# A change to a kernel

A Trainium2 kernel in raw Bass. Each change is traced through the code before it is run; then its result is given, and at the end why.

## The inputs

From the reference program:

~~~python
kernel_name = 'mk_conv_seq_d1_conv_nhwc64_d2a6d4'
_drawn_inputs = setup_inputs
def setup_inputs(seed: int = 0):
    np.random.seed(seed)
    _w = jnp.asarray
    def _rec_inputs():
        import jax
        import jax.numpy as jnp
        _gk = jax.random.key(seed)
        x = -7.109e-05 + 0.9999 * jax.random.normal(jax.random.fold_in(_gk, 1), (64, 128, 128, 64), jnp.float32)
        return x
    x = _rec_inputs()
    def _L0_conv_setup():
        import jax, jax.numpy as jnp
        import numpy as np
        B, H, W, C = (64, 128, 128, 64)
        BN_EPS = 0.001
        key = jax.random.key(seed)
        ks = jax.random.split(key, 12)
        u = lambda k, shape: jax.random.uniform(k, shape, jnp.float32, -0.05, 0.05)
        return {'x': jax.random.normal(ks[0], (B, H, W, C), jnp.float32), 'gamma': jnp.ones((C,), jnp.float32), 'beta': jnp.zeros((C,), jnp.float32), 'moving_mean': jax.random.normal(ks[1], (C,), jnp.float32) * 0.1, 'moving_var': jnp.ones((C,), jnp.float32) + jax.random.uniform(ks[2], (C,), jnp.float32) * 0.1, 'Wq': u(ks[3], (C, C)), 'bq': jnp.zeros((C,), jnp.float32), 'Wk': u(ks[4], (C, C)), 'bk': jnp.zeros((C,), jnp.float32), 'Wv': u(ks[5], (C, C)), 'bv': jnp.zeros((C,), jnp.float32), 'Wo': u(ks[6], (C, C)), 'bo': jnp.zeros((C,), jnp.float32)}
    _L0_conv_all = _L0_conv_setup()
    _L0_conv_in = {k: v for k, v in _L0_conv_all.items() if k in ('gamma', 'beta', 'moving_mean', 'moving_var', 'Wq', 'bq', 'Wk', 'bk', 'Wv', 'bv', 'Wo', 'bo', )}
    del _L0_conv_all
    return {
        "x": x,
        "L0_conv_gamma": _L0_conv_in["gamma"],
        "L0_conv_beta": _L0_conv_in["beta"],
        "L0_conv_moving_mean": _L0_conv_in["moving_mean"],
        "L0_conv_moving_var": _L0_conv_in["moving_var"],
        "L0_conv_Wq": _L0_conv_in["Wq"],
        "L0_conv_bq": _L0_conv_in["bq"],
        "L0_conv_Wk": _L0_conv_in["Wk"],
        "L0_conv_bk": _L0_conv_in["bk"],
        "L0_conv_Wv": _L0_conv_in["Wv"],
        "L0_conv_bv": _L0_conv_in["bv"],
        "L0_conv_Wo": _L0_conv_in["Wo"],
        "L0_conv_bo": _L0_conv_in["bo"],
    }
def setup_inputs(seed=0):
    import zlib
    import numpy as np
    out = dict(_drawn_inputs(seed))
    spreads = {'L0_conv_gamma': (1.0, 0.2),
     'L0_conv_beta': (0.0, 0.1),
     'L0_conv_bq': (0.0, 0.8),
     'L0_conv_bk': (0.0, 0.8),
     'L0_conv_bv': (0.0, 0.348),
     'L0_conv_bo': (0.0, 0.1)}
    factors = {'L0_conv_moving_var': 4.037, 'L0_conv_Wq': 8.0, 'L0_conv_Wk': 8.0, 'L0_conv_Wv': 7.619}
    for name, (base, spread) in spreads.items():
        noise = np.random.default_rng([zlib.crc32(name.encode()), seed]).standard_normal(out[name].shape)
        drawn = base * np.exp(spread * noise) if base else spread * noise
        out[name] = jnp.asarray(drawn.astype(out[name].dtype))
    for name, factor in factors.items():
        out[name] = (out[name] * factor).astype(out[name].dtype)
    return out
~~~

## The kernel

This version passes the check below. Parts that the changes do not touch are left out, as marked.

~~~python
from contextlib import ExitStack
import concourse.bass as bass
from concourse import mybir
F32 = mybir.dt.float32
ALU = mybir.AluOpType
ACT = mybir.ActivationFunctionType
AX_X = mybir.AxisListType.X
BN_EPS = 0.001
GROUP = 8
BODY = 8
SEMS = 4
DMA_INC = 16
def build(nc: bass.Bass, x, gamma, beta, mean, var, wq, bq, wk, bk, wv, bv, wo, bo, out):
    B, H, W, C = x.shape
    PAIRS = GROUP // 2
    HALF = GROUP // 2
    N = B * H // GROUP
    SCALE = float(C) ** -0.5
    assert W == 128 and 2 * C == 128 and N % BODY == 0 and N >= 4 * BODY
    x_groups = x.rearrange("b h w c -> (b h) w c").rearrange("(g s) w c -> g w s c", s=GROUP)
    x_blocks = x.rearrange("b h w c -> (b h) w c").rearrange("(g h k) (b t) (a c) -> g h a t (k b) c", h=2, k=GROUP // 2, t=32, c=32)
    out_groups = out.rearrange("b h w c -> (b h) w c").rearrange("(g s) w c -> g w s c", s=GROUP)
    with ExitStack() as ctx:
        def sb(name, shape, dtype=F32):
            return ctx.enter_context(nc.sbuf_tensor(name, shape, dtype))
        def psum(name, shape=(128, 512)):
            return ctx.enter_context(nc.psum_tensor(name, list(shape), F32))
        def sem(name):
            return ctx.enter_context(nc.semaphore(name))
        def sem_ring(name, size=SEMS):
            return [sem(f"{name}{i}") for i in range(size)]
        x_in = sb("x_in", [128, 8, GROUP, C])
        x_quads = sb("x_quads", [128, 8, PAIRS, W])
        xT = sb("xT", [128, 8, PAIRS, W])
# ... lines 35 to 37 left out
        row_stat = sb("row_stat", [128, 4, GROUP, 3])
        neg_top = sb("neg_top", [128, 4, GROUP])
        probs = sb("probs", [128, 4, GROUP, W])
        prob_sum = sb("prob_sum", [128, 4, GROUP])
        probsT = sb("probsT", [128, 2, GROUP, W])
        uT = sb("uT", [128, 2, PAIRS, W])
        inv_sum = sb("inv_sum", [128, 4, GROUP])
        attn = sb("attn", [128, 4, GROUP, C])
        y = sb("y", [128, 4, GROUP, C])
        NEG_MAX, NEG_CONST, ROW_CONST = 0, 1, 2
        ident = sb("ident", [128, 128])
# ... lines 49 to 54 left out
        w_fold = sb("w_fold", [C, 3, C])
        w_foldT = sb("w_foldT", [C, 3, 2, C])
# ... lines 57 to 63 left out
        col_tmp = sb("col_tmp", [C, 3])
        exp_first = sb("exp_first", [C, 1])
        row_tmp = sb("row_tmp", [128, 3, C])
        g_ps, probsT_ps = (psum(n) for n in ("g_ps", "probsT_ps"))
        uo_ps = [psum(f"uo_ps{i}") for i in range(2)]
        score_ps = [psum(f"score_ps{i}", (128, 2, 512)) for i in range(2)]
        x_loaded = sem_ring("x_loaded", 8)
        quads_loaded = sem_ring("quads_loaded", 8)
        y_stored = sem_ring("y_stored")
        g_made = sem_ring("g_made")
        scores_made = sem_ring("scores_made")
        probsT_a_made = sem_ring("probsT_a_made")
        probsT_b_made = sem_ring("probsT_b_made")
        u_made = sem_ring("u_made")
        o_made = sem_ring("o_made")
        xT_kept = sem_ring("xT_kept")
        g_kept = sem_ring("g_kept")
        u_kept = sem_ring("u_kept")
# ... lines 82 to 86 left out
        neg_top_a_found = sem_ring("neg_top_a_found")
        neg_top_b_found = sem_ring("neg_top_b_found")
        const_found = sem_ring("const_found")
        probs_a_found = sem_ring("probs_a_found")
        probs_b_found = sem_ring("probs_b_found")
        probsT_a_kept = sem_ring("probsT_a_kept")
        probsT_b_kept = sem_ring("probsT_b_kept")
        sum_inverted = sem_ring("sum_inverted")
        attn_kept = sem_ring("attn_kept")
        o_scaled = sem_ring("o_scaled")
# ... lines 97 to 104 left out
        COL_VAR, ROW_VAR, FOLDED, TRANSPOSED, BIASED, WIDE, DVE_READY = 1, 2, 23, 24, 25, 26, 34
        PARAM_DMAS = 4 + 4 + 5 + 3
        POOL_CONSTS = 3
        class Turn:
            def __init__(self, eng, r):
                self.eng, self.r, self.values = eng, r, {}
# ... lines 111 to 118 left out
        def uses(r, n):
            return count(r, n, SEMS, 1)
        def dma_uses(r, n):
            return count(r, n, SEMS, DMA_INC)
        def quad_uses(r, n):
            return count(r, n, 8, 4 * DMA_INC)
        def load_uses(r, n):
            return count(r, n, 8, DMA_INC)
        def group(r, n):
            return (r if isinstance(r, int) else r.r) * BODY + n
        def parts(n):
            return n % SEMS
        probsT_rows = probsT_ps[:].rearrange("p (s w) -> p s w", s=HALF)
        block = ctx.enter_context(nc.Block())
        def pipeline(eng, step):
            for t in range(-4, BODY):
                step(0, t, True)
            with eng.Fori(2, N // BODY - 1) as r:
                turn = Turn(eng, r)
                for t in range(BODY // 2):
                    step(turn, t, False)
            for t in range(BODY // 2 + 4):
                step(N // BODY - 1, t, True)
        def vector_adds(n):
            return n % 4 == 3
        def exists(r, n, peeled):
            return not peeled or 0 <= group(r, n) < N
        @block.sync
        def _(sp):
            for i, w in enumerate((wq, wk, wv, wo)):
                sp.dma_start(w_raw[:, i, :], w).then_inc(params_loaded, DMA_INC)
            sp.dma_start(norm_row[:, 4, :], bo.rearrange("(o c) -> o c", o=1).broadcast_to([128, C])).then_inc(params_loaded, DMA_INC)
            for i, v in enumerate((bq, bk, bv)):
                sp.dma_start(bias_col[:, i:i + 1], v.rearrange("(c o) -> c o", o=1)).then_inc(params_loaded, DMA_INC)
            def load(r, n, peeled):
                if not exists(r, n, peeled):
                    return
                if exists(r, n - 8, peeled):
                    sp.wait_ge(u_made[parts(n)], uses(r, n - 8))
                    sp.wait_ge(x_weighed[parts(n)], uses(r, n - 8))
                sp.dma_start(x_in[:, n % 8, :, :], x_groups[group(r, n)]).then_inc(x_loaded[n % 8], DMA_INC)
            def load_quads(r, n, peeled):
                if not exists(r, n, peeled):
                    return
                s = n % 8
                if exists(r, n - 8, peeled):
                    sp.wait_ge(xT_kept[parts(n | 1)], uses(r, (n - 8) | 1))
                for h in range(2):
                    for a in range(2):
                        q = 32 * (2 * h + a)
                        sp.dma_start(x_quads[q:q + 32, s].rearrange("p k (b c) -> p (k b) c", c=32),
                                     x_blocks[group(r, n), h, a]).then_inc(quads_loaded[s], DMA_INC)
            def store(r, n, peeled):
                if not exists(r, n, peeled):
                    return
                sp.wait_ge(y_found[parts(n)], uses(r, n))
                sp.dma_start(out_groups[group(r, n)], y[:, parts(n), :, :]).then_inc(y_stored[parts(n)], DMA_INC)
            def step(r, t, peeled):
                store(r, 2 * t - 6, peeled)
                load_quads(r, 2 * t + 8, peeled)
                load(r, 2 * t + 4, peeled)
                load(r, 2 * t + 5, peeled)
                store(r, 2 * t - 5, peeled)
                load_quads(r, 2 * t + 9, peeled)
            for t in range(2):
                for n in (2 * t, 2 * t + 1):
                    load_quads(0, n, True)
                for n in (2 * t, 2 * t + 1):
                    load(0, n, True)
            for n in range(4, 8):
                load_quads(0, n, True)
            for t in range(BODY):
                step(0, t, True)
            with sp.Fori(2, N // BODY - 2) as r:
                turn = Turn(sp, r)
                for t in range(BODY // 2):
                    step(turn, t, False)
            for t in range(BODY // 2):
                step(N // BODY - 2, t, True)
            for t in range(BODY // 2 + 4):
                step(N // BODY - 1, t, True)
            for s in y_stored:
                sp.wait_ge(s, DMA_INC * (N // SEMS))
        @block.gpsimd
        def _(pool):
            nc.gpsimd.memset(ident[:], 0.0).then_inc(pool_const, 1)
            nc.gpsimd.memset(w_g[:], 0.0).then_inc(pool_const, 1)
            nc.gpsimd.memset(w_o[:], 0.0).then_inc(pool_const, 1)
            pool.wait_ge(pool_const, POOL_CONSTS)
            nc.gpsimd.affine_select(out=ident[:], in_=ident[:], compare_op=ALU.not_equal, fill=1.0, base=0,
                                    pattern=[[-1, 128]], channel_multiplier=1).then_inc(pool_const, 1)
            weights_b = row_weights[:, None, :, :].broadcast_to([128, GROUP, 2, C])
            bias_b = out_bias[:, None, :].broadcast_to([128, GROUP, C])
            pool.wait_ge(dve_setup, DVE_READY)
            def weigh(r, n, peeled):
                if not exists(r, n, peeled):
                    return
                s = parts(n)
                pool.wait_ge(x_loaded[n % 8], load_uses(r, n))
                if exists(r, n - 4, peeled):
                    pool.wait_ge(const_found[parts(n | 1)], uses(r, (n - 4) | 1))
                    pool.wait_ge(x_scaled[s], uses(r, n - 4))
                nc.gpsimd.tensor_tensor(x_weighted[:, n % 4, :, 0:2 * C].rearrange("p s (h c) -> p s h c", h=2),
                                        x_in[:, n % 8, :, None, :].broadcast_to([128, GROUP, 2, C]),
                                        weights_b, ALU.mult).then_inc(x_weighed[s], 1)
            def add_bias(r, n, peeled):
                if not exists(r, n, peeled):
                    return
                s = parts(n)
                pool.wait_ge(x_weighed[s], uses(r, n))
                if exists(r, n - 8, peeled):
                    pool.wait_ge(y_found[s], uses(r, n - 8))
                nc.gpsimd.tensor_tensor(x_scaled_rows[:, n % 8], x_weighted[:, n % 4, :, 0:C], bias_b,
                                        ALU.add).then_inc(x_scaled[s], 1)
            def add_x(r, n, peeled):
                if not exists(r, n, peeled):
                    return
                s = parts(n)
                pool.wait_ge(attn_kept[s], uses(r, n))
                pool.wait_ge(x_scaled[s], uses(r, n))
                if exists(r, n - 4, peeled):
                    pool.wait_ge(y_stored[s], dma_uses(r, n - 4))
                nc.gpsimd.tensor_tensor(y[:, s], attn[:, s], x_scaled_rows[:, n % 8], ALU.add).then_inc(y_found[s], 1)
            def step(r, t, peeled):
                weigh(r, 2 * t + 2, peeled)
                weigh(r, 2 * t + 3, peeled)
                if vector_adds(2 * t - 5):
                    add_bias(r, 2 * t + 2, peeled)
                else:
                    add_x(r, 2 * t - 5, peeled)
                    add_bias(r, 2 * t + 2, peeled)
                add_bias(r, 2 * t + 3, peeled)
                add_x(r, 2 * t - 4, peeled)
            pipeline(pool, step)
        @block.scalar
        def _(act):
            for i, v in enumerate((gamma, beta, mean, var)):
                act.dma_start(norm_col[:, i:i + 1], v.rearrange("(c o) -> c o", o=1)).then_inc(params_loaded, DMA_INC)
                act.dma_start(norm_row[:, i, :], v.rearrange("(o c) -> o c", o=1).broadcast_to([128, C])).then_inc(params_loaded, DMA_INC)
            act.wait_ge(dve_setup, ROW_VAR)
            nc.scalar.activation(col_tmp[:, 1:2], col_tmp[:, 0:1], ACT.Sqrt).then_inc(act_setup, 1)
            nc.scalar.activation(row_tmp[:, 1, :], row_tmp[:, 0, :], ACT.Sqrt).then_inc(act_setup, 1)
            nc.scalar.activation(exp_first[:], norm_col[:, 3:4], ACT.Exp, scale=-1.0)
            def exponentials(r, n, peeled, rows):
                if not exists(r, n, peeled):
                    return
                s = parts(n)
                if 0 in rows:
                    act.wait_ge((neg_top_a_found if n % 2 == 0 else neg_top_found)[s], uses(r, n))
                    if exists(r, n - 4, peeled):
                        act.wait_ge(probsT_b_made[s], uses(r, n - 4))
                        act.wait_ge(sum_inverted[parts(n | 1)], uses(r, (n - 4) | 1))
                for q in rows:
                    if q == HALF and n % 2 == 0:
                        act.wait_ge(neg_top_b_found[s], uses(r, n))
                    last = nc.scalar.activation(probs[:, n % 4, q, :], score_ps[n % 2][:, q // PAIRS, q % PAIRS * W:(q % PAIRS + 1) * W],
                                                ACT.Exp, bias=neg_top[:, s, q:q + 1], accum_out=prob_sum[:, s, q:q + 1])
                    if q == HALF - 1:
                        last.then_inc(probs_a_found[s], 1)
                    if q == GROUP - 1:
                        last.then_inc(probs_b_found[s], 1)
            def keep_probsT(r, n, peeled, half):
                if not exists(r, n, peeled):
                    return
                s = parts(n)
                if half == 0:
                    act.wait_ge(probsT_a_made[s], uses(r, n))
                    if exists(r, n - 2, peeled):
                        act.wait_ge(u_made[parts(n - 2)], uses(r, n - 2))
                    nc.scalar.activation(probsT[:, n % 2, 0:HALF, :], probsT_rows, ACT.Copy).then_inc(probsT_a_kept[s], 1)
                else:
                    act.wait_ge(probsT_b_made[s], uses(r, n))
                    nc.scalar.activation(probsT[:, n % 2, HALF:GROUP, :], probsT_rows, ACT.Copy).then_inc(probsT_b_kept[s], 1)
            def keep_g(r, n, peeled):
                if not exists(r, n, peeled):
                    return
                s = parts(n)
                act.wait_ge(g_made[s], uses(r, n))
                if exists(r, n - 4, peeled):
                    act.wait_ge(scores_made[s], uses(r, n - 4))
                nc.scalar.activation(g[:, s].rearrange("p k w -> p (k w)"), g_ps[:],
                                     ACT.Identity, bias=g_bias[:, 0:1]).then_inc(g_kept[s], 1)
            def step(r, t, peeled):
                exponentials(r, 2 * t, peeled, range(0, 7))
                keep_probsT(r, 2 * t - 2, peeled, 0)
                exponentials(r, 2 * t, peeled, range(7, 8))
                keep_g(r, 2 * t + 2, peeled)
                exponentials(r, 2 * t + 1, peeled, range(0, 4))
                keep_g(r, 2 * t + 3, peeled)
                keep_probsT(r, 2 * t - 1, peeled, 0)
                exponentials(r, 2 * t + 1, peeled, range(4, 8))
                keep_probsT(r, 2 * t - 1, peeled, 1)
            pipeline(act, step)
        @block.vector
        def _(dve):
            done = [0]
            def chain(ins):
                done[0] += 1
                ins.then_inc(dve_setup, 1)
                dve.wait_ge(dve_setup, done[0])
# ... lines 319 to 344 left out
            chain(nc.vector.tensor_tensor(bias_fold[:], uo_ps[1][0:C, 0:3], bias_col[:], ALU.add))
            assert done[0] == FOLDED
            dve.wait_ge(pe_setup, 2)
            chain(nc.vector.tensor_copy(w_foldT[:], g_ps[0:C, 0:3 * 2 * C].rearrange("p (k h c) -> p k h c", k=3, h=2)))
            assert done[0] == TRANSPOSED
            chain(nc.vector.tensor_scalar(bias_fold[:, 0:1], bias_fold[:, 0:1], SCALE, None, ALU.mult))
            assert done[0] == BIASED
            chain(nc.vector.tensor_copy(bias_wide[:], bias_fold[:, :, None].broadcast_to([C, 3, 128])))
# ... lines 353 to 364 left out
            o_rows = [b[:].rearrange("p (s c) -> p s c", s=GROUP) for b in uo_ps]
            def scale(r, n, peeled):
                if not exists(r, n, peeled):
                    return
                s = parts(n)
                dve.wait_ge(sum_inverted[parts(n | 1)], uses(r, n | 1))
                dve.wait_ge(o_made[s], uses(r, n))
                if exists(r, n - 4, peeled):
                    dve.wait_ge(y_found[s], uses(r, n - 4))
                nc.vector.tensor_tensor(attn[:, s], o_rows[n % 2], inv_sum[:, s, :, None].broadcast_to([128, GROUP, C]),
                                        ALU.mult).then_inc(attn_kept[s], 1)
            def scale_in_place(r, n, peeled):
                if not exists(r, n, peeled):
                    return
                s = parts(n)
                dve.wait_ge(sum_inverted[s], uses(r, n))
                dve.wait_ge(o_made[s], uses(r, n))
                nc.vector.tensor_tensor(o_rows[n % 2], o_rows[n % 2], inv_sum[:, s, :, None].broadcast_to([128, GROUP, C]),
                                        ALU.mult).then_inc(o_scaled[s], 1)
            def add_in_place(r, n, peeled):
                if not exists(r, n, peeled):
                    return
                s = parts(n)
                dve.wait_ge(o_scaled[s], uses(r, n))
                dve.wait_ge(x_scaled[s], uses(r, n))
                if exists(r, n - 4, peeled):
                    dve.wait_ge(y_stored[s], dma_uses(r, n - 4))
                nc.vector.tensor_tensor(y[:, s], o_rows[n % 2], x_scaled_rows[:, n % 8], ALU.add).then_inc(y_found[s], 1)
            def invert_sums(r, n, peeled):
                if not exists(r, n, peeled):
                    return
                s = parts(n)
                dve.wait_ge(probs_b_found[s], uses(r, n))
                nc.vector.reciprocal(inv_sum[:, s - 1:s + 1, :], prob_sum[:, s - 1:s + 1, :]).then_inc(sum_inverted[s], 1)
            def find_max(r, n, peeled):
                if not exists(r, n, peeled):
                    return
                s = parts(n)
                dve.wait_ge(scores_made[s], uses(r, n))
                nc.vector.tensor_reduce(row_stat[:, s, :, NEG_MAX].rearrange("p (h k) -> p h k", h=2),
                                        score_ps[n % 2][:].rearrange("p h (k w) -> p h k w", k=PAIRS),
                                        AX_X, ALU.max, negate=True).then_inc(max_found[s], 1)
            def find_max_half(r, n, peeled, h):
                if not exists(r, n, peeled):
                    return
                s = parts(n)
                if h == 0:
                    dve.wait_ge(scores_made[s], uses(r, n))
                nc.vector.tensor_reduce(row_stat[:, s, h * HALF:(h + 1) * HALF, NEG_MAX],
                                        score_ps[n % 2][:, h, :].rearrange("p (k w) -> p k w", k=PAIRS),
                                        AX_X, ALU.max, negate=True).then_inc((max_a_found if h == 0 else max_b_found)[s], 1)
            def find_shift_half(r, n, peeled, h):
                if not exists(r, n, peeled):
                    return
                s = parts(n)
                dve.wait_ge((max_a_found if h == 0 else max_b_found)[s], uses(r, n))
                if h == 0:
                    dve.wait_ge(neg_const_found[parts(n | 1)], uses(r, n | 1))
                nc.vector.tensor_reduce(neg_top[:, s, h * HALF:(h + 1) * HALF],
                                        row_stat[:, s, h * HALF:(h + 1) * HALF, NEG_MAX:ROW_CONST + 1], AX_X,
                                        ALU.add).then_inc((neg_top_a_found if h == 0 else neg_top_b_found)[s], 1)
            def find_shift(r, n, peeled):
                if not exists(r, n, peeled):
                    return
                s = parts(n)
                dve.wait_ge(max_found[s], uses(r, n))
                dve.wait_ge(neg_const_found[parts(n | 1)], uses(r, n | 1))
                nc.vector.tensor_reduce(neg_top[:, s, :], row_stat[:, s, :, NEG_MAX:ROW_CONST + 1], AX_X,
                                        ALU.add).then_inc(neg_top_found[s], 1)
            def keep_u(r, n, peeled):
                if not exists(r, n, peeled):
                    return
                s = parts(n)
                dve.wait_ge(u_made[s], uses(r, n))
                if exists(r, n - 2, peeled):
                    dve.wait_ge(o_made[parts(n - 2)], uses(r, n - 2))
                nc.vector.tensor_copy(uT[:, n % 2], uo_ps[n % 2][:].rearrange("p (k w) -> p k w", k=PAIRS)) \
                    .then_inc(u_kept[s], 1)
            def find_const(r, n, peeled):
                if not exists(r, n, peeled):
                    return
                s = parts(n)
                dve.wait_ge(x_weighed[parts(n - 1)], uses(r, n - 1))
                dve.wait_ge(x_weighed[s], uses(r, n))
                nc.vector.tensor_reduce(row_stat[:, s - 1:s + 1, :, ROW_CONST], x_weighted[:, s - 1:s + 1, :, C:2 * C + 1],
                                        AX_X, ALU.add).then_inc(const_found[s], 1)
            def negate_const(r, n, peeled):
                if not exists(r, n, peeled):
                    return
                s = parts(n)
                dve.wait_ge(const_found[s], uses(r, n))
                nc.vector.tensor_reduce(row_stat[:, s - 1:s + 1, :, NEG_CONST], row_stat[:, s - 1:s + 1, :, ROW_CONST:ROW_CONST + 1],
                                        AX_X, ALU.add, negate=True).then_inc(neg_const_found[s], 1)
            def keep_probsT_b(r, n, peeled):
                if not exists(r, n, peeled):
                    return
                s = parts(n)
                dve.wait_ge(probsT_b_made[s], uses(r, n))
                if exists(r, n - 2, peeled):
                    dve.wait_ge(u_made[parts(n - 2)], uses(r, n - 2))
                nc.vector.tensor_copy(probsT[:, n % 2, HALF:GROUP, :], probsT_rows).then_inc(probsT_b_kept[s], 1)
            def transpose_x(r, n, peeled):
                if not exists(r, n, peeled):
                    return
                s = parts(n)
                dve.wait_ge(quads_loaded[(n - 1) % 8], quad_uses(r, n - 1))
                dve.wait_ge(quads_loaded[n % 8], quad_uses(r, n))
                if exists(r, n - 8, peeled):
                    dve.wait_ge(scores_made[s], uses(r, n - 8))
                nc.vector.transpose(xT[:, n % 8 - 1:n % 8 + 1].rearrange("p g k w -> p (g k w)"),
                                    x_quads[:, n % 8 - 1:n % 8 + 1].rearrange("p g k w -> p (g k w)")).then_inc(xT_kept[s], 1)
            def step(r, t, peeled):
                if vector_adds(2 * t - 5):
                    scale_in_place(r, 2 * t - 5, peeled)
                    invert_sums(r, 2 * t - 3, peeled)
                    negate_const(r, 2 * t + 1, peeled)
                    add_in_place(r, 2 * t - 5, peeled)
                else:
                    scale(r, 2 * t - 5, peeled)
                    invert_sums(r, 2 * t - 3, peeled)
                    negate_const(r, 2 * t + 1, peeled)
                for h in range(2):
                    find_max_half(r, 2 * t, peeled, h)
                    find_shift_half(r, 2 * t, peeled, h)
                find_max(r, 2 * t + 1, peeled)
                keep_u(r, 2 * t - 4, peeled)
                keep_u(r, 2 * t - 3, peeled)
                find_shift(r, 2 * t + 1, peeled)
                transpose_x(r, 2 * t + 7, peeled)
                keep_probsT_b(r, 2 * t - 2, peeled)
                find_const(r, 2 * t + 3, peeled)
                scale(r, 2 * t - 4, peeled)
            pipeline(dve, step)
        @block.tensor
        def _(pe):
            pe.wait_ge(dve_setup, FOLDED - 1)
            for i in range(3):
                last = nc.tensor.matmul(uo_ps[1][0:C, i:i + 1], w_raw[:, i, :], ab_col[:, 1:2], start=True, stop=True)
            last.then_inc(pe_setup, 1)
            pe.wait_ge(pool_const, POOL_CONSTS + 1)
            for i in range(3):
                for h in range(2):
                    last = nc.tensor.transpose(g_ps[0:C, (2 * i + h) * C:(2 * i + h + 1) * C], w_fold[:, i, :],
                                               ident[0:C, 0:C])
            last.then_inc(pe_setup, 1)
            pe.wait_ge(dve_setup, WIDE)
            wqT, wkT, wvT = (w_foldT[:, i].rearrange("p h c -> p (h c)") for i in range(3))
            for o, lhsT, rhs in ((0, wqT, w_foldT[:, 1, 0, :]),
# ... lines 513 to 517 left out
                last = nc.tensor.matmul(uo_ps[0][:, o:o + rhs.shape[1]], lhsT, rhs, start=True, stop=True)
            last.then_inc(pe_setup, 1)
            pe.wait_ge(dve_setup, DVE_READY)
            w_g_all = w_g[:].rearrange("p h c -> p (h c)")
            w_o_all = w_o[:].rearrange("p h c -> p (h c)")
            o_pairs = [b[:].rearrange("p (h k c) -> p h k c", h=2, k=PAIRS) for b in uo_ps]
            def scores(r, n, peeled):
                if not exists(r, n, peeled):
                    return
                s = parts(n)
                pe.wait_ge(g_kept[s], uses(r, n))
                if exists(r, n - 2, peeled):
                    pe.wait_ge(probs_b_found[parts(n - 2)], uses(r, n - 2))
                for k in range(PAIRS):
                    for h in range(2):
                        half = slice(h * C, (h + 1) * C)
                        last = nc.tensor.matmul(score_ps[n % 2][:, h, k * W:(k + 1) * W], g[half, s, k, :],
                                                xT[half, n % 8, k, :], start=True, stop=True)
                last.then_inc(scores_made[s], 1)
            def probs_times_x(r, n, peeled):
                if not exists(r, n, peeled):
                    return
                s = parts(n)
                pe.wait_ge(probsT_a_kept[s], uses(r, n))
                pe.wait_ge(probsT_b_kept[s], uses(r, n))
                if exists(r, n - 2, peeled):
                    if vector_adds(n - 2):
                        pe.wait_ge(y_found[parts(n - 2)], uses(r, n - 2))
                    else:
                        pe.wait_ge(attn_kept[parts(n - 2)], uses(r, n - 2))
                for k in range(PAIRS):
                    for h in range(2):
                        last = nc.tensor.matmul(uo_ps[n % 2][h * C:(h + 1) * C, k * W:(k + 1) * W], x_in[:, n % 8, PAIRS * h + k, :],
                                                probsT[:, n % 2, PAIRS * h + k, :], start=True, stop=True)
                last.then_inc(u_made[s], 1)
            def transpose_probs(r, n, peeled, half):
                if not exists(r, n, peeled):
                    return
                s = parts(n)
                if half == 0:
                    pe.wait_ge(probs_a_found[s], uses(r, n))
                    if exists(r, n - 1, peeled):
                        pe.wait_ge(probsT_b_kept[parts(n - 1)], uses(r, n - 1))
                else:
                    pe.wait_ge(probs_b_found[s], uses(r, n))
                    pe.wait_ge(probsT_a_kept[s], uses(r, n))
                for q in range(HALF):
                    last = nc.tensor.transpose(probsT_ps[:, q * W:(q + 1) * W], probs[:, n % 4, half * HALF + q, :], ident[:])
                last.then_inc((probsT_a_made if half == 0 else probsT_b_made)[s], 1)
            def project(r, n, peeled):
                if not exists(r, n, peeled):
                    return
                s = parts(n)
                pe.wait_ge(xT_kept[parts(n | 1)], uses(r, n | 1))
                if exists(r, n - 1, peeled):
                    pe.wait_ge(g_kept[parts(n - 1)], uses(r, n - 1))
                nc.tensor.matmul(g_ps[:], w_g_all, xT[:, n % 8].rearrange("p k w -> p (k w)"),
                                 start=True, stop=True).then_inc(g_made[s], 1)
            def output(r, n, peeled, pairs):
                if not exists(r, n, peeled):
                    return
                s = parts(n)
                if 0 in pairs:
                    pe.wait_ge(u_kept[s], uses(r, n))
                for k in pairs:
                    last = nc.tensor.matmul(o_pairs[n % 2][:, :, k, :], uT[:, n % 2, k, :], w_o_all, start=True, stop=True)
                if PAIRS - 1 in pairs:
                    last.then_inc(o_made[s], 1)
            def step(r, t, peeled):
                scores(r, 2 * t, peeled)
                scores(r, 2 * t + 1, peeled)
                probs_times_x(r, 2 * t - 4, peeled)
                probs_times_x(r, 2 * t - 3, peeled)
                transpose_probs(r, 2 * t - 2, peeled, 0)
                project(r, 2 * t + 2, peeled)
                output(r, 2 * t - 4, peeled, range(0, 1))
                transpose_probs(r, 2 * t - 2, peeled, 1)
                output(r, 2 * t - 4, peeled, range(1, PAIRS - 1))
                project(r, 2 * t + 3, peeled)
                transpose_probs(r, 2 * t - 1, peeled, 0)
                output(r, 2 * t - 4, peeled, range(PAIRS - 1, PAIRS))
                output(r, 2 * t - 3, peeled, range(PAIRS))
                transpose_probs(r, 2 * t - 1, peeled, 1)
            pipeline(pe, step)
_PARAMS = ["gamma", "beta", "moving_mean", "moving_var", "Wq", "bq", "Wk", "bk", "Wv", "bv", "Wo", "bo"]
def kernel(**inputs):
# ... lines 604 to 608 left out
    for name in ["x"] + ["L0_conv_" + p for p in _PARAMS]:
        a = np.ascontiguousarray(inputs[name])
        arrays[f"in_{name}"] = a
        aps.append(nc.dram_tensor(f"in_{name}", a.shape, mybir.dt.from_np(a.dtype), kind="ExternalInput").ap())
    aps.append(nc.dram_tensor("out_0", inputs["x"].shape, F32, kind="ExternalOutput").ap())
# ... lines 614 to 617 left out
~~~

## The check

Each version is built for the chip and then run in the instruction-level simulator with its race detector on. The run must end, and the outputs must be finite and agree with the reference within bounds. A version can fail by a data race, a semaphore race, a deadlock, NaN or inf, wrong values, a read of memory that it has not written, or a refusal by the build. The simulator fills memory that was never written with NaN and refuses most reads of bytes that still belong to an earlier tile. The race detector takes semaphore waits and drains, with what follows from them, as order. Queue order serves between TensorE's matmuls and transposes, except in the row-tile case below; on another engine it does not order a compute instruction's write after an earlier compute instruction's read, whatever the distance. It also counts as data races, when nothing orders them, two engines on one PSUM bank and 32-partition quadrant, reads included; two matmuls from different row tiles of one tiling mode into one bank and quadrant; and two Pool instructions in which different Q7 cores both read or both write the same 16 partitions, the cores being counted from each operand's start partition. A wait on an engine's compute instruction covers its earlier compute instructions. Most reads of SBUF or PSUM bytes last written under another tensor's name are refused, padding included.

## Change 1, to the kernel above

~~~diff
--- before.py
+++ after.py
@@ -39,7 +39,7 @@
         neg_top = sb("neg_top", [128, 4, GROUP])
         probs = sb("probs", [128, 4, GROUP, W])
         prob_sum = sb("prob_sum", [128, 4, GROUP])
-        probsT = sb("probsT", [128, 2, GROUP, W])
+        probsT = sb("probsT", [128, 4, GROUP, W])
         uT = sb("uT", [128, 2, PAIRS, W])
         inv_sum = sb("inv_sum", [128, 4, GROUP])
         attn = sb("attn", [128, 4, GROUP, C])
@@ -64,7 +64,7 @@
         col_tmp = sb("col_tmp", [C, 3])
         exp_first = sb("exp_first", [C, 1])
         row_tmp = sb("row_tmp", [128, 3, C])
-        g_ps, probsT_ps = (psum(n) for n in ("g_ps", "probsT_ps"))
+        tg_ps = psum("tg_ps", (128, 2, 512))
         uo_ps = [psum(f"uo_ps{i}") for i in range(2)]
         score_ps = [psum(f"score_ps{i}", (128, 2, 512)) for i in range(2)]
         x_loaded = sem_ring("x_loaded", 8)
@@ -72,8 +72,7 @@
         y_stored = sem_ring("y_stored")
         g_made = sem_ring("g_made")
         scores_made = sem_ring("scores_made")
-        probsT_a_made = sem_ring("probsT_a_made")
-        probsT_b_made = sem_ring("probsT_b_made")
+        probsT_made = sem_ring("probsT_made")
         u_made = sem_ring("u_made")
         o_made = sem_ring("o_made")
         xT_kept = sem_ring("xT_kept")
@@ -87,8 +86,7 @@
         neg_top_a_found = sem_ring("neg_top_a_found")
         neg_top_b_found = sem_ring("neg_top_b_found")
         const_found = sem_ring("const_found")
-        probs_a_found = sem_ring("probs_a_found")
-        probs_b_found = sem_ring("probs_b_found")
+        probs_found = sem_ring("probs_found")
         probsT_a_kept = sem_ring("probsT_a_kept")
         probsT_b_kept = sem_ring("probsT_b_kept")
         sum_inverted = sem_ring("sum_inverted")
@@ -128,7 +126,8 @@
             return (r if isinstance(r, int) else r.r) * BODY + n
         def parts(n):
             return n % SEMS
-        probsT_rows = probsT_ps[:].rearrange("p (s w) -> p s w", s=HALF)
+        probsT_halves = tg_ps[:].rearrange("p h (s w) -> p s h w", s=GROUP)
+        probsT_parts = [probsT[:, i].rearrange("p s (h w) -> p s h w", h=2) for i in range(4)]
         block = ctx.enter_context(nc.Block())
         def pipeline(eng, step):
             for t in range(-4, BODY):
@@ -140,7 +139,7 @@
             for t in range(BODY // 2 + 4):
                 step(N // BODY - 1, t, True)
         def vector_adds(n):
-            return n % 4 == 3
+            return n % 4 == 2
         def exists(r, n, peeled):
             return not peeled or 0 <= group(r, n) < N
         @block.sync
@@ -242,13 +241,11 @@
             def step(r, t, peeled):
                 weigh(r, 2 * t + 2, peeled)
                 weigh(r, 2 * t + 3, peeled)
-                if vector_adds(2 * t - 5):
-                    add_bias(r, 2 * t + 2, peeled)
-                else:
-                    add_x(r, 2 * t - 5, peeled)
-                    add_bias(r, 2 * t + 2, peeled)
+                add_x(r, 2 * t - 5, peeled)
+                add_bias(r, 2 * t + 2, peeled)
                 add_bias(r, 2 * t + 3, peeled)
-                add_x(r, 2 * t - 4, peeled)
+                if not vector_adds(2 * t - 4):
+                    add_x(r, 2 * t - 4, peeled)
             pipeline(pool, step)
         @block.scalar
         def _(act):
@@ -266,29 +263,26 @@
                 if 0 in rows:
                     act.wait_ge((neg_top_a_found if n % 2 == 0 else neg_top_found)[s], uses(r, n))
                     if exists(r, n - 4, peeled):
-                        act.wait_ge(probsT_b_made[s], uses(r, n - 4))
+                        act.wait_ge(probsT_made[s], uses(r, n - 4))
                         act.wait_ge(sum_inverted[parts(n | 1)], uses(r, (n - 4) | 1))
                 for q in rows:
                     if q == HALF and n % 2 == 0:
                         act.wait_ge(neg_top_b_found[s], uses(r, n))
                     last = nc.scalar.activation(probs[:, n % 4, q, :], score_ps[n % 2][:, q // PAIRS, q % PAIRS * W:(q % PAIRS + 1) * W],
                                                 ACT.Exp, bias=neg_top[:, s, q:q + 1], accum_out=prob_sum[:, s, q:q + 1])
-                    if q == HALF - 1:
-                        last.then_inc(probs_a_found[s], 1)
                     if q == GROUP - 1:
-                        last.then_inc(probs_b_found[s], 1)
-            def keep_probsT(r, n, peeled, half):
-                if not exists(r, n, peeled):
-                    return
-                s = parts(n)
-                if half == 0:
-                    act.wait_ge(probsT_a_made[s], uses(r, n))
-                    if exists(r, n - 2, peeled):
-                        act.wait_ge(u_made[parts(n - 2)], uses(r, n - 2))
-                    nc.scalar.activation(probsT[:, n % 2, 0:HALF, :], probsT_rows, ACT.Copy).then_inc(probsT_a_kept[s], 1)
+                        last.then_inc(probs_found[s], 1)
+            def keep_probsT(r, n, peeled):
+                if not exists(r, n, peeled):
+                    return
+                s = parts(n)
+                act.wait_ge(probsT_made[s], uses(r, n))
+                if exists(r, n - 4, peeled):
+                    act.wait_ge(u_made[s], uses(r, n - 4))
+                if n % 2 == 0:
+                    nc.scalar.activation(probsT_parts[n % 4][:, :, 0], probsT_halves[:, :, 0], ACT.Copy).then_inc(probsT_a_kept[s], 1)
                 else:
-                    act.wait_ge(probsT_b_made[s], uses(r, n))
-                    nc.scalar.activation(probsT[:, n % 2, HALF:GROUP, :], probsT_rows, ACT.Copy).then_inc(probsT_b_kept[s], 1)
+                    nc.scalar.activation(probsT_parts[n % 4], probsT_halves, ACT.Copy).then_inc(probsT_a_kept[s], 1)
             def keep_g(r, n, peeled):
                 if not exists(r, n, peeled):
                     return
@@ -296,18 +290,16 @@
                 act.wait_ge(g_made[s], uses(r, n))
                 if exists(r, n - 4, peeled):
                     act.wait_ge(scores_made[s], uses(r, n - 4))
-                nc.scalar.activation(g[:, s].rearrange("p k w -> p (k w)"), g_ps[:],
+                nc.scalar.activation(g[:, s].rearrange("p k w -> p (k w)"), tg_ps[:, n % 2],
                                      ACT.Identity, bias=g_bias[:, 0:1]).then_inc(g_kept[s], 1)
             def step(r, t, peeled):
-                exponentials(r, 2 * t, peeled, range(0, 7))
-                keep_probsT(r, 2 * t - 2, peeled, 0)
-                exponentials(r, 2 * t, peeled, range(7, 8))
+                keep_probsT(r, 2 * t - 2, peeled)
+                exponentials(r, 2 * t, peeled, range(0, 2))
+                keep_probsT(r, 2 * t - 1, peeled)
+                exponentials(r, 2 * t, peeled, range(2, 8))
                 keep_g(r, 2 * t + 2, peeled)
-                exponentials(r, 2 * t + 1, peeled, range(0, 4))
                 keep_g(r, 2 * t + 3, peeled)
-                keep_probsT(r, 2 * t - 1, peeled, 0)
-                exponentials(r, 2 * t + 1, peeled, range(4, 8))
-                keep_probsT(r, 2 * t - 1, peeled, 1)
+                exponentials(r, 2 * t + 1, peeled, range(0, 8))
             pipeline(act, step)
         @block.vector
         def _(dve):
@@ -345,7 +337,7 @@
             chain(nc.vector.tensor_tensor(bias_fold[:], uo_ps[1][0:C, 0:3], bias_col[:], ALU.add))
             assert done[0] == FOLDED
             dve.wait_ge(pe_setup, 2)
-            chain(nc.vector.tensor_copy(w_foldT[:], g_ps[0:C, 0:3 * 2 * C].rearrange("p (k h c) -> p k h c", k=3, h=2)))
+            chain(nc.vector.tensor_copy(w_foldT[:], tg_ps[0:C, 0, 0:3 * 2 * C].rearrange("p (k h c) -> p k h c", k=3, h=2)))
             assert done[0] == TRANSPOSED
             chain(nc.vector.tensor_scalar(bias_fold[:, 0:1], bias_fold[:, 0:1], SCALE, None, ALU.mult))
             assert done[0] == BIASED
@@ -377,7 +369,7 @@
                 if not exists(r, n, peeled):
                     return
                 s = parts(n)
-                dve.wait_ge(sum_inverted[s], uses(r, n))
+                dve.wait_ge(sum_inverted[parts(n | 1)], uses(r, n | 1))
                 dve.wait_ge(o_made[s], uses(r, n))
                 nc.vector.tensor_tensor(o_rows[n % 2], o_rows[n % 2], inv_sum[:, s, :, None].broadcast_to([128, GROUP, C]),
                                         ALU.mult).then_inc(o_scaled[s], 1)
@@ -394,7 +386,7 @@
                 if not exists(r, n, peeled):
                     return
                 s = parts(n)
-                dve.wait_ge(probs_b_found[s], uses(r, n))
+                dve.wait_ge(probs_found[s], uses(r, n))
                 nc.vector.reciprocal(inv_sum[:, s - 1:s + 1, :], prob_sum[:, s - 1:s + 1, :]).then_inc(sum_inverted[s], 1)
             def find_max(r, n, peeled):
                 if not exists(r, n, peeled):
@@ -455,14 +447,14 @@
                 dve.wait_ge(const_found[s], uses(r, n))
                 nc.vector.tensor_reduce(row_stat[:, s - 1:s + 1, :, NEG_CONST], row_stat[:, s - 1:s + 1, :, ROW_CONST:ROW_CONST + 1],
                                         AX_X, ALU.add, negate=True).then_inc(neg_const_found[s], 1)
-            def keep_probsT_b(r, n, peeled):
-                if not exists(r, n, peeled):
-                    return
-                s = parts(n)
-                dve.wait_ge(probsT_b_made[s], uses(r, n))
-                if exists(r, n - 2, peeled):
-                    dve.wait_ge(u_made[parts(n - 2)], uses(r, n - 2))
-                nc.vector.tensor_copy(probsT[:, n % 2, HALF:GROUP, :], probsT_rows).then_inc(probsT_b_kept[s], 1)
+            def keep_probsT(r, n, peeled):
+                if not exists(r, n, peeled):
+                    return
+                s = parts(n)
+                dve.wait_ge(probsT_made[s], uses(r, n))
+                if exists(r, n - 4, peeled):
+                    dve.wait_ge(u_made[s], uses(r, n - 4))
+                nc.vector.tensor_copy(probsT_parts[n % 4][:, :, 1], probsT_halves[:, :, 1]).then_inc(probsT_b_kept[s], 1)
             def transpose_x(r, n, peeled):
                 if not exists(r, n, peeled):
                     return
@@ -474,15 +466,10 @@
                 nc.vector.transpose(xT[:, n % 8 - 1:n % 8 + 1].rearrange("p g k w -> p (g k w)"),
                                     x_quads[:, n % 8 - 1:n % 8 + 1].rearrange("p g k w -> p (g k w)")).then_inc(xT_kept[s], 1)
             def step(r, t, peeled):
-                if vector_adds(2 * t - 5):
-                    scale_in_place(r, 2 * t - 5, peeled)
-                    invert_sums(r, 2 * t - 3, peeled)
-                    negate_const(r, 2 * t + 1, peeled)
-                    add_in_place(r, 2 * t - 5, peeled)
-                else:
-                    scale(r, 2 * t - 5, peeled)
-                    invert_sums(r, 2 * t - 3, peeled)
-                    negate_const(r, 2 * t + 1, peeled)
+                scale(r, 2 * t - 5, peeled)
+                keep_probsT(r, 2 * t - 2, peeled)
+                invert_sums(r, 2 * t - 3, peeled)
+                negate_const(r, 2 * t + 1, peeled)
                 for h in range(2):
                     find_max_half(r, 2 * t, peeled, h)
                     find_shift_half(r, 2 * t, peeled, h)
@@ -491,9 +478,12 @@
                 keep_u(r, 2 * t - 3, peeled)
                 find_shift(r, 2 * t + 1, peeled)
                 transpose_x(r, 2 * t + 7, peeled)
-                keep_probsT_b(r, 2 * t - 2, peeled)
                 find_const(r, 2 * t + 3, peeled)
-                scale(r, 2 * t - 4, peeled)
+                if vector_adds(2 * t - 4):
+                    scale_in_place(r, 2 * t - 4, peeled)
+                    add_in_place(r, 2 * t - 4, peeled)
+                else:
+                    scale(r, 2 * t - 4, peeled)
             pipeline(dve, step)
         @block.tensor
         def _(pe):
@@ -504,7 +494,7 @@
             pe.wait_ge(pool_const, POOL_CONSTS + 1)
             for i in range(3):
                 for h in range(2):
-                    last = nc.tensor.transpose(g_ps[0:C, (2 * i + h) * C:(2 * i + h + 1) * C], w_fold[:, i, :],
+                    last = nc.tensor.transpose(tg_ps[0:C, 0, (2 * i + h) * C:(2 * i + h + 1) * C], w_fold[:, i, :],
                                                ident[0:C, 0:C])
             last.then_inc(pe_setup, 1)
             pe.wait_ge(dve_setup, WIDE)
@@ -521,25 +511,28 @@
             w_g_all = w_g[:].rearrange("p h c -> p (h c)")
             w_o_all = w_o[:].rearrange("p h c -> p (h c)")
             o_pairs = [b[:].rearrange("p (h k c) -> p h k c", h=2, k=PAIRS) for b in uo_ps]
-            def scores(r, n, peeled):
-                if not exists(r, n, peeled):
-                    return
-                s = parts(n)
-                pe.wait_ge(g_kept[s], uses(r, n))
-                if exists(r, n - 2, peeled):
-                    pe.wait_ge(probs_b_found[parts(n - 2)], uses(r, n - 2))
-                for k in range(PAIRS):
+            def scores(r, n, peeled, pairs):
+                if not exists(r, n, peeled):
+                    return
+                s = parts(n)
+                if 0 in pairs:
+                    pe.wait_ge(g_kept[s], uses(r, n))
+                    if exists(r, n - 2, peeled):
+                        pe.wait_ge(probs_found[parts(n - 2)], uses(r, n - 2))
+                for k in pairs:
                     for h in range(2):
                         half = slice(h * C, (h + 1) * C)
                         last = nc.tensor.matmul(score_ps[n % 2][:, h, k * W:(k + 1) * W], g[half, s, k, :],
                                                 xT[half, n % 8, k, :], start=True, stop=True)
-                last.then_inc(scores_made[s], 1)
+                if PAIRS - 1 in pairs:
+                    last.then_inc(scores_made[s], 1)
             def probs_times_x(r, n, peeled):
                 if not exists(r, n, peeled):
                     return
                 s = parts(n)
                 pe.wait_ge(probsT_a_kept[s], uses(r, n))
-                pe.wait_ge(probsT_b_kept[s], uses(r, n))
+                if n % 2 == 0:
+                    pe.wait_ge(probsT_b_kept[s], uses(r, n))
                 if exists(r, n - 2, peeled):
                     if vector_adds(n - 2):
                         pe.wait_ge(y_found[parts(n - 2)], uses(r, n - 2))
@@ -548,30 +541,40 @@
                 for k in range(PAIRS):
                     for h in range(2):
                         last = nc.tensor.matmul(uo_ps[n % 2][h * C:(h + 1) * C, k * W:(k + 1) * W], x_in[:, n % 8, PAIRS * h + k, :],
-                                                probsT[:, n % 2, PAIRS * h + k, :], start=True, stop=True)
+                                                probsT[:, n % 4, PAIRS * h + k, :], start=True, stop=True)
                 last.then_inc(u_made[s], 1)
-            def transpose_probs(r, n, peeled, half):
-                if not exists(r, n, peeled):
-                    return
-                s = parts(n)
-                if half == 0:
-                    pe.wait_ge(probs_a_found[s], uses(r, n))
-                    if exists(r, n - 1, peeled):
-                        pe.wait_ge(probsT_b_kept[parts(n - 1)], uses(r, n - 1))
+            def await_transposes(r, n, peeled):
+                if not exists(r, n, peeled):
+                    return
+                s = parts(n)
+                pe.wait_ge(probs_found[s], uses(r, n))
+                if exists(r, n - 1, peeled):
+                    pe.wait_ge(probsT_a_kept[parts(n - 1)], uses(r, n - 1))
+                if n % 2 == 0:
+                    if exists(r, n + 3, peeled):
+                        pe.wait_ge(g_kept[parts(n + 2)], uses(r, n + 2))
+                        pe.wait_ge(g_kept[parts(n + 3)], uses(r, n + 3))
                 else:
-                    pe.wait_ge(probs_b_found[s], uses(r, n))
-                    pe.wait_ge(probsT_a_kept[s], uses(r, n))
-                for q in range(HALF):
-                    last = nc.tensor.transpose(probsT_ps[:, q * W:(q + 1) * W], probs[:, n % 4, half * HALF + q, :], ident[:])
-                last.then_inc((probsT_a_made if half == 0 else probsT_b_made)[s], 1)
+                    pe.wait_ge(probsT_b_kept[parts(n - 1)], uses(r, n - 1))
+            def transpose_probs(r, n, peeled):
+                if not exists(r, n, peeled):
+                    return
+                s = parts(n)
+                for q in range(GROUP):
+                    for h in range(2):
+                        half = slice(h * C, (h + 1) * C)
+                        last = nc.tensor.transpose(tg_ps[:, h, q * C:(q + 1) * C], probs[half, n % 4, q, :], ident[half, half])
+                last.then_inc(probsT_made[s], 1)
             def project(r, n, peeled):
                 if not exists(r, n, peeled):
                     return
                 s = parts(n)
                 pe.wait_ge(xT_kept[parts(n | 1)], uses(r, n | 1))
-                if exists(r, n - 1, peeled):
-                    pe.wait_ge(g_kept[parts(n - 1)], uses(r, n - 1))
-                nc.tensor.matmul(g_ps[:], w_g_all, xT[:, n % 8].rearrange("p k w -> p (k w)"),
+                if exists(r, n - n % 2 - 3, peeled):
+                    pe.wait_ge(probsT_a_kept[parts(n - n % 2 - 3)], uses(r, n - n % 2 - 3))
+                elif exists(r, n - 2, peeled):
+                    pe.wait_ge(g_kept[parts(n - 2)], uses(r, n - 2))
+                nc.tensor.matmul(tg_ps[:, n % 2], w_g_all, xT[:, n % 8].rearrange("p k w -> p (k w)"),
                                  start=True, stop=True).then_inc(g_made[s], 1)
             def output(r, n, peeled, pairs):
                 if not exists(r, n, peeled):
@@ -584,20 +587,20 @@
                 if PAIRS - 1 in pairs:
                     last.then_inc(o_made[s], 1)
             def step(r, t, peeled):
-                scores(r, 2 * t, peeled)
-                scores(r, 2 * t + 1, peeled)
+                transpose_probs(r, 2 * t - 2, peeled)
+                scores(r, 2 * t, peeled, range(PAIRS))
+                scores(r, 2 * t + 1, peeled, range(PAIRS - 1))
+                await_transposes(r, 2 * t - 1, peeled)
+                scores(r, 2 * t + 1, peeled, range(PAIRS - 1, PAIRS))
+                transpose_probs(r, 2 * t - 1, peeled)
                 probs_times_x(r, 2 * t - 4, peeled)
                 probs_times_x(r, 2 * t - 3, peeled)
-                transpose_probs(r, 2 * t - 2, peeled, 0)
                 project(r, 2 * t + 2, peeled)
-                output(r, 2 * t - 4, peeled, range(0, 1))
-                transpose_probs(r, 2 * t - 2, peeled, 1)
-                output(r, 2 * t - 4, peeled, range(1, PAIRS - 1))
                 project(r, 2 * t + 3, peeled)
-                transpose_probs(r, 2 * t - 1, peeled, 0)
-                output(r, 2 * t - 4, peeled, range(PAIRS - 1, PAIRS))
-                output(r, 2 * t - 3, peeled, range(PAIRS))
-                transpose_probs(r, 2 * t - 1, peeled, 1)
+                output(r, 2 * t - 4, peeled, range(PAIRS))
+                output(r, 2 * t - 3, peeled, range(PAIRS - 1))
+                await_transposes(r, 2 * t, peeled)
+                output(r, 2 * t - 3, peeled, range(PAIRS - 1, PAIRS))
             pipeline(pe, step)
 _PARAMS = ["gamma", "beta", "moving_mean", "moving_var", "Wq", "bq", "Wk", "bk", "Wv", "bv", "Wo", "bo"]
 def kernel(**inputs):
~~~

### Trace

1. Hunks in order.
- `probsT` goes from 2 to 4 slots, adding 8192 bytes per partition.
- `g_ps` and `probsT_ps` become `tg_ps` (128, 2, 512), two banks.
- Rings `probsT_a_made`/`probsT_b_made` merge into `probsT_made`; `probs_a_found`/`probs_b_found` merge into `probs_found`.
- Views `probsT_halves` and `probsT_parts` are new.
- `vector_adds` moves from residue 3 to residue 2, and Pool's step follows it.
- ACT: `keep_probsT` and the step order; `keep_g` reads `tg_ps[:, n % 2]`.
- DVE: set-up copy, `scale_in_place` wait, `invert_sums`, `keep_probsT`, step.
- PE: set-up transposes, split `scores`, `probs_times_x` waits, `await_transposes`, half-row transposes, `project`, step.

2. Space. PSUM holds 2 (`tg_ps`) + 2 (`uo_ps`) + 4 (`score_ps`) = 8 banks of 2 KiB, exactly the capacity. The SBUF growth is small against the printed buffers.

3. Values of the transposes. `transpose(tg_ps[:, h, q*C:(q+1)*C], probs[half, n % 4, q, :], ident[half, half])` has input [64, 128] and output [128, 64]. `ident[64:128, 64:128]` is a diagonal of ones. So `tg_ps[key, h, 64q+i]` = `probs[64h+i, q, key]`. `probsT_halves[p, s, h, w]` reads bank h at column 64s+w, and `probsT_parts` puts it at row s, column 64h+w. That is the old `probsT[key, q, query]`. Eight times 64 fills 512 columns, so no output crosses a bank.

4. Row tiles. h=0 uses rows 0-63 and writes bank 0 only; h=1 uses rows 64-127 and writes bank 1 only. Can two row tiles meet in one bank? Within a group they cannot. `project` uses all 128 rows and is separated from transposes by waits on the readers (steps 5 and 6). Set-up transposes use rows 0-63 in bank 0, and DVE copies them out before `pe.wait_ge(dve_setup, DVE_READY)`.

5. `tg_ps` start-up. PE at t=-1 projects 0 and 1. At t=0 `scores` waits for `g_kept` 0 and 1; project(2) finds -1 absent and waits g_kept(0), project(3) waits g_kept(1). Then `await_transposes(0)` waits probs_found(0), g_kept(2), g_kept(3). At t=1 transposes(0) overwrite both banks, all readers finished. `await_transposes(1)` waits a_kept(0) and b_kept(0), which cover ACT's read of bank 0 and DVE's of bank 1. project(4) and project(5) both wait a_kept(1); the odd copy of both banks is ACT's alone.

6. Middle and last trips of the same banks. At step t, transposes(2t-2) follow the preceding `await_transposes(2t-2)`: a_kept(2t-3), g_kept(2t), g_kept(2t+1). The Fori edge works: t=3 awaits n=6 and the next turn transposes -2, the same group. In the last body n=6 has no n+3, and groups 8 and 9 are not projected, so nothing is missing. ACT's `keep_g` cannot meet DVE's copy in bank 1, since `project` comes after b_kept(2t-2) was awaited. The Trainium skill forbids two engines in one bank and quadrant; ACT in bank 0 beside DVE in bank 1 is allowed.

7. `probsT` writers and readers. Slot n%4 is rewritten after u_made(n-4) on both engines. `probs_times_x` reads n%4 after a_kept(n), and for even n also b_kept(n). For odd n ACT writes all columns, so no b wait is needed. On even n the two engines write columns 0:64 and 64:128 of each row, disjoint bytes. Every byte is written before its read.

8. Does `probs` or `score_ps` lose protection? exp(n) waits probsT_made(n-4) before rewriting `probs`. `scores(n)` still waits probs_found(n-2) on its first pair and increments only on pair 3. The split `range(0, 2)`, `range(2, 8)` keeps q=4 in the second call, which waits `neg_top_b_found`, so ACT enters bank 1 only after DVE has left it. Odd groups wait for the whole `neg_top_found`.

9. Deadlock at step t. PE's transposes(2t-2) need nothing new. scores(2t) and the first three pairs of scores(2t+1) need ACT of step t-1. await(2t-1) needs ACT's first instruction of step t and DVE's `keep_probsT(2t-2)`, whose only DVE predecessor is scale(2t-5). That needs o_made(2t-5), issued at the end of PE step t-1. ACT's keep(2t-1) sits after exponentials 0 and 1 of 2t, which need find_shift_half(2t,0), fed by scores(2t), already issued. No cycle there.

10. Deadlock in the second half. probs_times_x(2t-4) and (2t-3) need kept copies of ACT/DVE step t-1, scale(2t-6) at the end of DVE step t-1, and scale(2t-5) at the start of step t. project(2t+2) needs a_kept(2t-1), before ACT's `keep_g`. PE's await(2t) needs exponentials(2t) and both g copies; DVE's keep_u and scale(2t-4) need only earlier u_made and output(2t-4). The last output pair of 2t-3 is needed by DVE only at step t+1. No cycle.

11. `vector_adds` at residue 2. y_found[2] is incremented only by DVE, the other three only by Pool, so each semaphore keeps one source. attn_kept[2] is never incremented; its waits are skipped through `if vector_adds(n - 2)` and `if not vector_adds(2 * t - 4)`. `scale_in_place` for even n now waits `sum_inverted[parts(n | 1)]`, the ring entry really incremented. uo_ps[0] is released to PE by y_found(n).

12. Pool order. add_bias(2t+2) waits y_found(2t-6), from DVE step t-1 when residue 2; that needs y_stored(2t-10), whose store lies at SP step t-2. add_bias(2t+3) waits y_found(2t-5), made by `add_x` just before. It ends.

13. DVE write after read without queue order. invert_sums(2t-3) overwrites inverses read by scale(2t-8) and scale(2t-7). scale(2t-5) waited o_made(2t-5), reached through probs_times_x(2t-5), which waited attn_kept(2t-7), covering both. negate_const(2t+1) follows probs_found(2t-3), which covers find_shift(2t-3). find_const(2t+3) follows scores_made(2t+1), reached through probs_found(2t-1), covering find_shift(2t-1). Moving the old `keep_probsT_b` removed no needed wait.

14. Operands. ACT and DVE may read PSUM; the odd copy has partition plus three free dims, 1024 elements over two banks, within 4K. Pool touches no PSUM. The `count` helper is partly left out; its new offsets stay in the range already used.

15. Forecast: no fault follows from the printed lines. The riskiest access is the transposes' overwrite of both banks that also hold g; it is closed by `pe.wait_ge(g_kept[parts(n + 3)], uses(r, n + 3))` with the a_kept and b_kept waits. A pass is expected.

Verdict before the run: it passes the check (chance of passing: 88 in 100).

### Result

The version passed the check. It also gave the right result on a Trainium2 chip.

## Why change 1 passed

A near version failed with a data race:

~~~text
RaceCondition: Single-core race (core 0)
WRITE(xT) without proper synchronization with prior op READ(xT) which is PE instruction #69, but this WRITE is only synchronized with PE instructions through #68.
Prior Instruction I-2457 :  PE Matmult wait:S[probsT_b_kept0]>=1 out=[dt.float32@tg_ps_set:[[1024, 128], [1, 64]]] in=[dt.float32@xT_set:[[4096, 64], [1, 64]], dt.float32@g_set:[[2048, 64], [1, 128]]] start_tensor_calc=True stop_tensor_calc=True tile_size=(64, 128) tile_position=(0, 0) 
Current Instruction I-1719 : DVE StreamTranspose wait:S[scores_made1]>=1 out=[dt.float32@xT_set:[[4096, 128], [1, 1024]]] in=[dt.float32@x_quads_set:[[4096, 128], [1, 1024]]]  update:S[xT_kept1]++1
~~~

From that version to this one (the hunks that bear on the fault; 4 others are left out):

~~~diff
--- before.py
+++ after.py
@@ -555,5 +557,8 @@
                 else:
                     pe.wait_ge(probsT_b_kept[parts(n - 1)], uses(r, n - 1))
-                nc.tensor.matmul(tg_ps[:, 0, 0:C], g[0:C, 0, 0, :], xT[0:C, 0, 0, 0:C], start=True, stop=True)
+            def transpose_probs(r, n, peeled):
+                if not exists(r, n, peeled):
+                    return
+                s = parts(n)
                 for q in range(GROUP):
                     for h in range(2):
~~~

The sensitive place is reuse of `xT`. `transpose_x` rewrites two slots after `dve.wait_ge(scores_made[s], uses(r, n - 8))`, which is enough only if no PE read of the old slots comes after the last `scores` matmul. Here the PE readers of `xT` are `project(n)` and `scores(n)`. The increment sits on the final pair (`if PAIRS - 1 in pairs:`), and a wait on it covers earlier PE instructions, so both groups of the rewritten pair are covered.

The near version had a further reader inside the transpose function: `nc.tensor.matmul(tg_ps[:, 0, 0:C], g[0:C, 0, 0, :], xT[0:C, 0, 0, 0:C], ...)`, always on slot 0. The message's PE #69 has that shape and waits `probsT_b_kept0>=1`, so it is the copy belonging to group 1. It likely races with `transpose_x` for group 9 (slots 0 and 1, wait `scores_made1>=1`). DVE's order reaches only #68, likely the last matmul of `scores(3)`, which `find_max(3)` had waited for. Nothing makes DVE wait for #69. Deleting that matmul removes the late reader. The deciding rule is the checker's need for a wait between a read and a later write on another engine; in the version that passed, the wait on `scores_made` covers every PE read of the old `xT` slots. The skill likewise says that engines synchronize only through semaphores.

The trace in hindsight. Steps 5 to 7 hold: the `tg_ps` and `probsT` orders recount correctly. The `xT` reuse that broke the near version was never closed; no step quotes `transpose_x`'s wait on `scores_made`. Step 10 is false where it says keep_u and scale(2t-4) "need only earlier u_made and output(2t-4)": `keep_u` also waits o_made(n-2), and `scale` waits `sum_inverted[parts(n | 1)]` and y_found(n-4). All of these come from earlier work, so the no-cycle result stands. Step 14 rests on the left-out `count`. The pass settles the operand shapes and the absence of deadlock for this run.

To carry over. When matmuls are added, moved or split on TensorE, list every reader of each reused buffer and check that the semaphore its next writer waits on is incremented at or after the last of them.
